# A change to a kernel

A Trainium2 kernel in raw Bass for eight cores. Each change is traced through the code before it is run; then its result is given, and at the end why.

## The inputs

The reference program's inputs, by name, type and shape, before any split over the cores:

~~~text
x: float32 [2, 512, 1024]
ctx_4096: float32 [2, 1024, 1024]
L0_attn_Wq: float32 [1024, 1024]
L0_attn_Wk: float32 [1024, 1024]
L0_attn_Wv: float32 [1024, 1024]
L0_attn_Wo: float32 [1024, 1024]
L0_xattn_x1_scale: float32 [1]
L0_xattn_x1_zp: float32 [1]
L0_xattn_x2_scale: float32 [1]
L0_xattn_x2_zp: float32 [1]
L0_ffn_gate_w: float32 [2752, 1024]
L0_ffn_up_w: float32 [2752, 1024]
L0_ffn_down_w: float32 [1024, 2752]
L0_ffn_gate_a: float32 [16, 1024]
L0_ffn_gate_b: float32 [2752, 16]
L0_ffn_up_a: float32 [16, 1024]
L0_ffn_up_b: float32 [2752, 16]
L0_ffn_down_a: float32 [16, 2752]
L0_ffn_down_b: float32 [1024, 16]
~~~

## The kernel

This version passes the check below. Parts that the changes do not touch are left out, as marked.

~~~python
import numpy as np
import concourse.bass as bass
from concourse import mybir
F32 = mybir.dt.float32
F32R = mybir.dt.float32r
BF16 = mybir.dt.bfloat16
FP16 = mybir.dt.float16
ALU = mybir.AluOpType
ACT = mybir.ActivationFunctionType
AX = mybir.AxisListType
NCORES = 8
P = 128
BATCH, SEQ, D = 2, 512, 1024
NK = D // P
KC = SEQ // P
NH, HD = 32, 32
HG = P // HD
NG = NH // HG
HALF = 512
# ... lines 20 to 26 left out
P_SCALE = 8192.0
ROUND = float(1.5 * 2 ** 23)
QMID, QMAX = 128.0, 255.0
KCH = 4
# ... lines 31 to 33 left out
DCOL = ((0, 346, 346), (346, 348, 348), (694, 346, 330))
LAST_BANKS = (2, 0, 1)
LAST_TILES = -(-LASTW // P)
SLOT = 2 * DW
# ... lines 38 to 40 left out
NATT = O0 + 4
def _ffn_chunks():
    order, gate, up, down = [], {}, {}, {}
    n = NATT
# ... lines 45 to 61 left out
NCH = NATT + len(FFN)
# ... lines 63 to 65 left out
LOW = ["G" if c < 2 or O0 <= c < NATT else "V" for c in range(NCH)]
RAW_CYCLE = ["e4", "b1", "e0", "e1", "e2", "e3", "b2", "b3", "e5", "e6", "e7", "b4", "b0"]
def raw_slot(c):
    return f"b{c % BASE_RAW}" if c < NATT else RAW_CYCLE[(c - NATT) % len(RAW_CYCLE)]
# ... lines 70 to 74 left out
QUARTERS = 4
SCORE_LAG, TURN_LAG, AV_LAG = 7, 9, 10
SUM_LAG, NORM_LAG = 13, 14
HIGH_SLOT = {O0 - 2: (4, 5, 6, 7), O0 - 1: (8, 9, 10, 11), O0: (16, 17, 18, 19), O0 + 1: (20, 21, 22, 23), O0 + 2: (24, 25, 26, 27),
             O0 + 3: (28, 29, 30, 31), O0 + 4: (32, 32, 33, 33), O0 + 5: (36, 36, 37, 37), O0 + 6: (39, 39, 40, 40)}
LOW_SLOT = {9: (4, 4, 4, 4), 10: (8, 10, 12, 14), 11: (16, 18, 20, 22), NATT: (34, 35, 36, 37),
            NATT + 1: (38, 39, 40, 40), NATT + 2: (42, 43)}
OUT_SLOT = [[32, 33, 34, 35, 37, 39, 42], [35, 36, 37, 38, 39, 40, 41]]
RESIDUAL_SLOT = [36, 38]
# ... lines 84 to 90 stand in the diff
def scored(i):
    first = i - SCORE_LAG
    return (first, first + 1) if first % 2 == 0 and 0 <= first < NH else ()
def loaded_count(c):
    users = RAW_USERS[raw_slot(c)]
    return sum(32 if K0 <= n < O0 else 16 for n in users[:users.index(c) + 1])
UNITS = [(0, 0), (0, 1), (1, 0), (1, 1), (0, 2), (0, 3), (1, 2), (1, 3)]
UNITS += [(c, t) for c in range(2, NCH) if not K0 <= c < O0 for t in range(KC if c in (4, 5) else 1)]
def used_count(c, t=None):
# ... lines 100 to 102 left out
def wait(eng, sem, count):
    if count > 0:
        eng.wait_ge(sem, count)
class Memory:
    def __init__(self, nc, start):
        self.nc, self.top = nc, start
    def new(self, name, shape, dt):
        size = int(np.prod(shape[1:])) * (2 if dt in (BF16, FP16) else 4)
        at = self.top
        self.top += -(-size // 32) * 32
        return self.nc.alloc_sbuf_tensor_at(name, shape, dt, offset=at), at
    def over(self, at, name, shape, dt):
        return self.nc.alloc_sbuf_tensor_at(name, shape, dt, offset=at)
def build_program(nc):
    x_in = nc.dram_tensor("x", (KC, P, D), F32, kind="ExternalInput").ap()
    ctx_in = nc.dram_tensor("ctx", (NK, P, D), F32, kind="ExternalInput").ap()
    tab_in = nc.dram_tensor("tab", (P, P + 2 * HD + 2 * KC * HD), F32, kind="ExternalInput").ap()
    quant_in = nc.dram_tensor("quant", (4,), F32, kind="ExternalInput").ap()
    watt = nc.dram_tensor("watt", (NATT, P, KCH, HALF), F32, kind="ExternalInput").ap()
# ... lines 122 to 124 left out
    gu_a = nc.dram_tensor("gu_a", (P, NK, R3), F32, kind="ExternalInput").ap()
# ... lines 126 to 129 left out
    xT_hi, at_region = mem.new("xT_hi", [P, NK, SEQ], F32R)
    xT_lo, _ = mem.new("xT_lo", [P, NK, SEQ], F32R)
# ... lines 132 to 140 left out
    assert at_region + 4 * SLOT * 3 <= at_region + 8 * NK * SEQ <= at_region + 4 * SLOT * 4
# ... lines 142 to 144 left out
    for i in range(BASE_RAW):
        one, at = mem.new(f"base_raw{i}", [P, SLOT], F32)
        base_raw.append(one)
        base_lo.append(mem.over(at, f"base_lo{i}", [P, SLOT], F32R))
    w_hi, _ = mem.new("w_hi", [P, NW, SLOT], F32R)
    q2, at_q2 = mem.new("q2", [P, NK, D], BF16)
# ... lines 151 to 166 left out
    a_raw = mem.over(at_pT, "a_raw", [P, NK, R3], F32)
    a_hi = mem.over(at_pT + 4 * NK * R3, "a_hi", [P, NK, R3], F32R)
    a_lo = mem.over(at_pT + 8 * NK * R3, "a_lo", [P, NK, R3], F32R)
# ... lines 170 to 173 left out
    xres, _ = mem.new("xres", [P, D], F32)
    attn, at_attn = mem.new("attn", [P, D], F32)
    xn = mem.over(at_attn, "xn", [P, D], F32)
    angles = mem.over(at_attn, "angles", [P, 2, KC, HG, HD], F32)
    sil = mem.over(at_attn, "sil", [P, HALF], F32)
    hid = mem.over(at_attn + 4 * HALF, "hid", [P, HALF], F32)
# ... lines 180 to 186 left out
    code = mem.over(at_rope_k, "code", [P, D], BF16)
    q1T = mem.over(at_rope_k + 2 * D, "q1T", [P, NK, P], BF16)
    tab, _ = mem.new("tab_sb", [P, P + 2 * HD + 2 * KC * HD], F32)
    ident_b, _ = mem.new("ident_b", [P, P], BF16)
    ones, _ = mem.new("ones", [P, P], BF16)
# ... lines 192 to 195 left out
    mv, _ = mem.new("mv", [P, KC + 2, 2], F32)
    var, _ = mem.new("var", [P, KC + 2], F32)
    dev, _ = mem.new("dev", [P, KC + 2], F32)
    rstd, _ = mem.new("rstd", [P, KC + 2], F32)
# ... lines 200 to 203 left out
    warm, _ = mem.new("warm", [P, 2], F32)
# ... lines 205 to 211 left out
    S1, Z1, S2, Z2, R1, R2, D1, D2, S12, S12D1, KDD, CSC, CBI = (scal[:, i:i + 1] for i in range(13))
    bank = [nc.alloc_psum_tensor(f"bank{i}", [P, HALF], F32) for i in range(8)]
# ... lines 214 to 223 left out
    def width(c):
        if c < NATT:
            return KCH * HALF
        kind, b, _ = FFN[c - NATT]
        return {"g": KCH * HALF, "u": KCH * HALF, "gu": KCH * 2 * LASTW}.get(kind, 2 * DW)
    def chunk_source(c):
        if c < NATT:
            return watt[c]
        kind, b, i = FFN[c - NATT]
# ... lines 233 to 235 left out
    sem = nc.alloc_semaphore
    x_loaded = [[sem(f"x_loaded{t}_{h}") for h in range(2)] for t in range(KC)]
    tab_loaded, quant_loaded = sem("tab_loaded"), sem("quant_loaded")
    c_loaded = [sem(f"c_loaded{i}") for i in range(NCR)]
    raw_loaded = {s: sem(f"raw_loaded_{s}") for s in RAW_USERS}
    a_loaded, db_loaded = sem("a_loaded"), sem("db_loaded")
    gb_loaded = [sem(f"gb_loaded{i}") for i in range(2)]
    stored = sem("stored")
    first_hi_made, w_hi_made, used = sem("first_hi_made"), sem("w_hi_made"), sem("used")
    low_made = {"V": sem("low_made_vector"), "G": sem("low_made_pool")}
    dve_seq, const_made, eps_made, scal_made = (sem(n) for n in ("dve_seq", "const_made", "eps_made", "scal_made"))
    ln_var, ln_dev, ln_rstd = sem("ln_var"), sem("ln_dev"), sem("ln_rstd")
    ln_x = [sem("ln_x_by_vector"), sem("ln_x_by_scalar")]
    x_turned, x_hi_made, x_lo_made = sem("x_turned"), sem("x_hi_made"), sem("x_lo_made")
    rope_ab, rope_c = sem("rope_ab"), sem("rope_c")
    angles_made, angles_turned, rope_k_made, keys_made, k_swapped, k_sin, k_cos, k_sum, k_hi, k_lo = (sem(n) for n in (
        "angles_made", "angles_turned", "rope_k_made", "keys_made", "k_swapped", "k_sin", "k_cos", "k_sum", "k_hi", "k_lo"))
    rope_turned, rope_hi, rope_lo = sem("rope_turned"), sem("rope_hi"), sem("rope_lo")
    v1_made, v_rest, v2_made, v3_made = (sem(n) for n in ("v1_made", "v_rest", "v2_made", "v3_made"))
    c_scaled, c_rounded, c_coded = sem("c_scaled"), sem("c_rounded"), sem("c_coded")
    score_done, max_made, exp_done = sem("score_done"), sem("max_made"), sem("exp_done")
    p_turned, p_hi_made, p_lo_made, av_done = (sem(n) for n in ("p_turned", "p_hi_made", "p_lo_made", "av_done"))
    rinv_made, o_summed, o_normed = sem("rinv_made"), sem("o_summed"), sem("o_normed")
# ... lines 259 to 266 stand in the diff
    sil_made, hid_made = sem("sil_made"), sem("hid_made")
    h_turned, h_hi_made, h_lo_made = sem("h_turned"), sem("h_hi_made"), sem("h_lo_made")
    t2_made, t2_turned, t2_hi, t2_lo, lora_done, t2_done = (sem(n) for n in ("t2_made", "t2_turned", "t2_hi", "t2_lo", "lora_done", "t2_done"))
    y_added, y_done = sem("y_added"), sem("y_done")
    X_BANK = [(6, 7), (4, 5)]
    Q_BANK = [4, 7]
    S_BANK = [4, 5]
    O_BANK = 7
    Y_BANK = [0, 1]
    P_BANK = [6, 2]
    A_BANK = 3
    C_BANK = [2, 3]
# ... lines 279 to 283 left out
    def gate_bank(b):
        return 2 * (b % 2)
    def up_bank(b):
        return 2 * (b % 2) + (b < NB - 1)
# ... lines 288 to 290 left out
    with block:
        @block.sync
        def _(sp):
            def load_chunk(c):
# ... lines 295 to 309 left out
                src = chunk_source(c)
                if K0 <= c < O0:
                    pair = c - K0
                    at = slice(2 * P * (pair % 2), 2 * P * (pair % 2 + 1))
                    for i in range(2):
                        sp.dma_start(raw(c)[:, 8 * P * i:8 * P * (i + 1)].rearrange("p (k c) -> p k c", k=KCH),
                                     watt[K0 + 2 * (pair // 2) + i][:, :, at]).then_inc(raw_loaded[s], 16)
                elif src is not None:
                    sp.dma_start(raw(c)[:, 0:width(c)], src.rearrange("p k c -> p (k c)")).then_inc(raw_loaded[s], 16)
                else:
                    _, b, i = FFN[c - NATT]
# ... lines 321 to 323 left out
            def load_context(i):
                wait(sp, c_coded, i - NCR + 1)
# ... lines 326 to 333 left out
            for t in range(KC):
                for h in range(2):
                    cols = slice(h * HALF, (h + 1) * HALF)
                    sp.dma_start((xtile[t] if t else xres)[:, cols], x_in[t][:, cols]).then_inc(x_loaded[t][h], 16)
# ... lines 338 to 357 left out
            for c in range(NATT, NCH):
                if c == after_attention:
                    sp.wait_ge(av_done, NH)
                    sp.dma_start(a_raw[:, :, :], gu_a).then_inc(a_loaded, 16)
                if c == NATT + len(RAW_CYCLE):
                    sp.wait_ge(prod_done, 2)
# ... lines 364 to 368 left out
            for i, j in enumerate(LAST_BANKS):
                at, _, n = DCOL[j]
                sp.wait_ge(y_done, i + 1)
                sp.dma_start(out[:, at:at + n], xres[:, at:at + n]).then_inc(stored, 16)
            sp.wait_ge(stored, 16 * len(DCOL))
        @block.tensor
        def _(pe):
# ... lines 376 to 392 left out
            def project(c, t, parts=(0, 1, 2)):
                kind, h, i = PROJ[c]
                dst = bank[Q_BANK[h] if kind == "q" else t][:, :]
# ... lines 396 to 399 left out
            def turn_x(t):
                for h in range(2):
                    pe.wait_ge(ln_x[t % 2], 2 * (t // 2) + h + 1)
                    wait(pe, x_lo_made, 2 * (t - 2) + h + 1 if t >= 2 else 0)
# ... lines 404 to 440 left out
            def score(pair):
# ... lines 442 to 444 left out
                wait(pe, exp_done, pair[0])
                pe.wait_ge(k_lo, g + 1)
                for n, (q, k) in enumerate(((qT_hi, kT_hi), (qT_hi, kT_lo), (qT_lo, kT_hi))):
                    for i in pair:
                        rows = slice(HD * (i % HG), HD * (i % HG + 1))
# ... lines 450 to 453 left out
            def turn_prob(i):
                pe.wait_ge(exp_done, i + 1)
                wait(pe, p_lo_made, i - 1)
# ... lines 457 to 462 left out
            def attend(i):
# ... lines 464 to 468 left out
                if i % HG == 0:
                    wait(pe, o_summed, i // HG)
                dst = bank[O_BANK][:, 3 * HD * (i % HG):3 * HD * (i % HG + 1)]
                for c in range(KC):
                    high = (pT_hi, 3 * HD)
                    low = (pT_lo, 2 * HD)
                    for part, n in ((high, low) if c == 0 else (low, high)):
                        last = pe.matmul(dst[:, 0:n], part[:, i % NPT, c * P:(c + 1) * P], vp[i // HH][:, c, i % HH, 0:n],
                                         start=(c == 0 and n == 3 * HD), stop=(c == KC - 1 and n == 3 * HD))
                last.then_inc(av_done, 1)
            def turn_attn(g):
# ... lines 480 to 482 left out
                wait(pe, a_lo_made, g)
                pe.transpose(bank[A_BANK][:, 0:P], attn[:, g * P:(g + 1) * P], ident).then_inc(a_turned, 1)
            def output_product(g, h):
# ... lines 486 to 490 left out
                    weights_hi(c)
                    weights_lo(c)
                hi, lo = weights(c, HALF)
                for part, (a, w) in enumerate(((aT_hi, hi), (aT_lo, hi), (aT_hi, lo))):
                    last = pe.matmul(bank[Y_BANK[h]][:, :], a[:, g, :], w[:, k, :], start=(g == 0 and part == 0),
                                     stop=False)
                if k == KCH - 1:
                    last.then_inc(used, 1)
# ... lines 499 to 505 stand in the diff
                    hi, lo = weights(c, HALF)
                    a, w = ((aT_hi, hi), (aT_lo, hi), (aT_hi, lo))[part]
                    last = pe.matmul(bank[Y_BANK[h]][:, :], a[:, g, :], w[:, k, :], start=False, stop=(part == 1))
                    if part == 1:
                        last.then_inc(used, 1)
            def add_residual(h):
                pe.wait_ge(x_loaded[0][h], 16)
                pe.matmul(bank[Y_BANK[h]][:, :], ident, xres[:, h * HALF:(h + 1) * HALF], start=False, stop=False)
            def column_sums(h, part):
                for k in range(KCH * part, KCH * (part + 1)):
                    last = pe.matmul(bank[S_BANK[h]][:, :], ones[:, :], q2[:, k, h * HALF:(h + 1) * HALF],
                                     start=(k == 0), stop=(k == NK - 1))
                if part == 1:
                    last.then_inc(col_done, 1)
            def keep_warm(n, idle_bank):
                for _ in range(n):
                    pe.matmul(bank[idle_bank][:, 0:P], ones[:, :], ones[:, :], start=True, stop=True)
            pe.wait_ge(const_made, 1)
            keep_warm(WARM[0], 0)
# ... lines 525 to 555 left out
            for i in range(NSLOT):
# ... lines 557 to 572 left out
                    attend(i - AV_LAG)
                if at_slot(i, NORM_LAG) is not None:
                    turn_attn(at_slot(i, NORM_LAG))
                if i == COLUMN_SLOT:
                    pe.wait_ge(c_coded, NK)
                    pe.wait_ge(exp_done, NH)
                    column_sums(0, 0)
            last_output_product(NG - 1)
            column_sums(0, 1)
# ... lines 582 to 605 stand in the diff
                for k in range(KCH):
                    last = pe.transpose(bank[4 + h][:, k * P:(k + 1) * P],
                                        xn[:, (KCH * h + k) * P:(KCH * h + k + 1) * P], ident)
                last.then_inc(x3_turned, 1)
            def lora_inputs():
                pe.wait_ge(ga_lo, 1)
                pe.wait_ge(x3_lo_made, 2)
                for n, (a, xT) in enumerate(((a_hi, x3T_hi), (a_hi, x3T_lo), (a_lo, x3T_hi))):
                    for k in range(NK):
                        last = pe.matmul(bank[6][0:R3, 0:P], a[:, k, :], xT[:, k, :],
                                         start=(n == 0 and k == 0), stop=(n == 2 and k == NK - 1))
                last.then_inc(t_done, 1)
            def gate_or_up(b, first, dst, n, parts):
                for i in range(2):
                    c = first + i
                    weights_hi(c)
                    for part in range(3):
                        if first == GATE[0] and part < 2:
                            pe.wait_ge((x3_hi_made, x3_lo_made)[part], i + 1)
                        last = product(c, dst[:, 0:n], lambda k: x3T_hi[:, KCH * i + k, :],
                                       lambda k: x3T_lo[:, KCH * i + k, :], n, i == 0, False, (part,))
# ... lines 627 to 636 left out
                for j, part in enumerate(parts):
                    last = pe.matmul(dst[:, j * m:(j + 1) * m], t_st[:, :], gb_st[b % 2][:, part, 0:m],
                                     start=False, stop=(j == len(parts) - 1))
                last.then_inc(used, 1)
            def turn_hidden(b):
                pe.wait_ge(hid_made, b + 1)
                wait(pe, h_lo_made, b)
                n = block_width(b)
                for m in range(-(-n // P)):
                    rows = min(P, n - m * P)
                    last = pe.transpose(bank[H_BANK][0:rows, m * P:(m + 1) * P], hid[:, m * P:m * P + rows], ident)
# ... lines 648 to 651 left out
            def lora_term(j):
                at, _, n = DCOL[j]
                pe.matmul(bank[L_BANK[j]][:, 0:n], t2_st[:, :], db_st[:, at:at + n],
                          start=(j == 2), stop=True).then_inc(lora_done, 1)
            def down_step(b, c, n, m, j):
# ... lines 657 to 660 left out
                at, cols, _ = DCOL[j]
                at += (m % 2) * DW
                h, w = (hT_lo if n == 1 else hT_hi), (low(c) if n == 2 else w_hi[:, c % NW, :])
                return pe.matmul(bank[D_BANK[j]][:, 0:cols], h[0:rows, b % 2, m, :], w[0:rows, at:at + cols],
# ... lines 665 to 693 left out
            for b in range(NB):
                if b >= 2:
                    pe.wait_ge(hid_made, b - 1)
# ... lines 697 to 719 left out
        def _(act):
            def split_high(c):
# ... lines 722 to 725 left out
                nc.scalar.activation(w_hi[:, c % NW, 0:width(c)], raw(c)[:, 0:width(c)], ACT.Copy).then_inc(w_hi_made, 1)
# ... lines 727 to 735 left out
            def root(k, n, m=1):
                act.wait_ge(ln_var, k)
                nc.scalar.activation(dev[:, n:n + m], mv[:, n:n + m, 1], ACT.Sqrt, bias=eps[:, :]).then_inc(ln_dev, 1)
            def normalise(t):
                act.wait_ge(ln_rstd, t // 2 + 1)
                for h in range(2):
                    cols = slice(h * HALF, (h + 1) * HALF)
                    nc.scalar.activation(xtile[t][:, cols], xtile[t][:, cols], ACT.Identity, scale=rstd[:, t:t + 1],
                                         bias=shift[:, t:t + 1]).then_inc(ln_x[1], 1)
            def x_high(t):
                for h in range(2):
                    act.wait_ge(x_turned, 2 * t + h + 1)
                    nc.scalar.activation(xT_hi[:, KCH * h:KCH * (h + 1), t * P:(t + 1) * P],
                                         bank[X_BANK[t % 2][h]][:, :].rearrange("p (k t) -> p k t", k=KCH),
                                         ACT.Copy).then_inc(x_hi_made, 1)
            def rope_high(h):
                act.wait_ge(rope_turned, h + 1)
                nc.scalar.activation(qT_hi[:, KCH * h:KCH * (h + 1), :],
                                     bank[Q_BANK[h]][:, :].rearrange("p (g t) -> p g t", g=KCH),
                                     ACT.Copy).then_inc(rope_hi, 1)
            def keys_high(g):
                act.wait_ge(k_sum, g + 1)
                wait(act, score_done, HG * (g - 1))
                nc.scalar.activation(kT_hi[:, g % 2, :], bank[g % 2][:, :], ACT.Copy).then_inc(k_hi, 1)
            def value_first(v):
                h, t = v // KC, v % KC
                act.wait_ge(used, project_count("v", h, t))
                nc.scalar.activation(vp[h][:, t, :, 0:HD],
                                     bank[t][:, :].rearrange("p (h d) -> p h d", d=HD), ACT.Copy).then_inc(v1_made, 1)
            def context_affine(i):
                act.wait_ge(c_loaded[i % NCR], 16 * (i // NCR + 1))
                nc.scalar.activation(c_raw[i % NCR][:, :], c_raw[i % NCR][:, :], ACT.Relu,
                                     scale=R2, bias=Z2).then_inc(c_scaled, 1)
            def context_code(i):
                act.wait_ge(c_rounded, i + 1)
                nc.scalar.activation(q2[:, i, :], c_raw[i % NCR][:, :], ACT.Identity, bias=unround[:, :]).then_inc(c_coded, 1)
            def exponent(i):
                act.wait_ge(max_made, i + 1)
                wait(act, p_turned, i - NPROB + 1)
                nc.scalar.activation(prob[:, i % NPROB, :], bank[S_BANK[i % 2]][:, :], ACT.Exp, bias=neg_max[:, i:i + 1],
                                     accum_out=sums[:, i:i + 1]).then_inc(exp_done, 1)
            def prob_high(i):
                act.wait_ge(p_turned, i + 1)
                wait(act, av_done, i - NPT + 1)
                nc.scalar.activation(pT_hi[:, i % NPT, :], bank[p_bank(i)][:, :], ACT.Copy,
                                     scale=P_SCALE).then_inc(p_hi_made, 1)
            def attn_high(g):
                act.wait_ge(a_turned, g + 1)
                nc.scalar.activation(aT_hi[:, g, :], bank[A_BANK][:, 0:P], ACT.Copy).then_inc(a_hi_made, 1)
            act.wait_ge(const_made, 1)
            act.wait_ge(eps_made, 1)
            nc.scalar.activation(warm[:, 0:1], warm[:, 1:2], ACT.Sqrt)
            root(1, 0, 2)
            normalise(1)
# ... lines 790 to 793 left out
            normalise(3)
            act.wait_ge(tab_loaded, 16)
            nc.scalar.activation(ident_b[:, :], ident, ACT.Copy)
            x_high(2)
            x_high(3)
            nc.scalar.activation(warm[:, 0:1], warm[:, 1:2], ACT.Exp)
# ... lines 800 to 815 left out
            for i in range(2):
                act.wait_ge(angles_turned, i + 1)
                nc.scalar.activation(rope_k[:, i, :], bank[5 + i][:, :], ACT.Copy).then_inc(rope_k_made, 1)
# ... lines 819 to 826 left out
            context_affine(NK - 1)
            context_code(NK - 2)
            context_code(NK - 1)
            rope_high(1)
            for i in range(NSLOT):
# ... lines 832 to 834 left out
                    exponent(n)
                if at_slot(i, QUARTERS - 1) is not None:
                    keys_high(at_slot(i, QUARTERS - 1))
                if at_slot(i, NORM_LAG) is not None:
                    attn_high(at_slot(i, NORM_LAG))
                for c, slots in HIGH_SLOT.items():
                    for j in range(4):
                        if i == slots[j]:
                            split_quarter(c, j)
# ... lines 844 to 858 stand in the diff
            def lora_high(b):
                n = block_width(b)
                act.wait_ge(gb_loaded[b % 2], 16 * (b // 2 + 1))
                if b < 2:
                    act.wait_ge(prod_done, 2)
                else:
# ... lines 865 to 875 stand in the diff
            nc.scalar.activation(t_st[:, :], bank[6][0:R3, 0:P], ACT.Copy).then_inc(t_hi, 1)
            lora_high(1)
            def silu(b):
# ... lines 879 to 885 stand in the diff
                    act.wait_ge(used, used_count(DOWN[b - 2] + 1))
                n = block_width(b)
                for m in range(0, n, HALF if n == HALF else P):
                    rows, cols = min(P, n - m), HALF if n == HALF else P
                    last = nc.scalar.activation(hT_hi[0:rows, b % 2, :, :].rearrange("p m t -> p (m t)")[:, m:m + cols],
                                                bank[H_BANK][0:rows, m:m + cols], ACT.Copy)
                last.then_inc(h_hi_made, 1)
            for c in range(NATT + NW, NCH + NW):
                for b in range(NB):
# ... lines 895 to 902 left out
                if c == GATE[2] + NW:
                    act.wait_ge(db_loaded, 16)
                    nc.scalar.activation(db_st[:, :], db_raw[:, :], ACT.Copy).then_inc(db_hi, 1)
            hidden_high(NB - 1)
            act.wait_ge(t2_done, 1)
            _, cols, _ = DCOL[2]
            nc.scalar.activation(t2[:, :].rearrange("p (c r) -> p c r", c=3)[:, :, 0:RANK],
                                 bank[D_BANK[2]][:, cols - RANK:cols].unsqueeze(1).broadcast_to([P, 3, RANK]),
                                 ACT.Copy).then_inc(t2_made, 1)
            act.wait_ge(t2_turned, 1)
            nc.scalar.activation(t2_st[:, :], bank[H_BANK][0:R3, 0:P], ACT.Copy).then_inc(t2_hi, 1)
        @block.gpsimd
        def _(pool):
            def split_low(c):
                if LOW[c] == "G":
                    pool.wait_ge(*high_count(c))
                    n = width(c)
                    nc.gpsimd.tensor_tensor(low(c)[:, 0:n], raw(c)[:, 0:n], w_hi[:, c % NW, 0:n].bitcast(F32),
                                            ALU.subtract).then_inc(low_made["G"], 1)
            def split_low_quarters(c):
                pool.wait_ge(*high_count(c))
                n = width(c) // 4
                for j in range(4):
                    cols = slice(j * n, (j + 1) * n)
                    last = nc.gpsimd.tensor_tensor(low(c)[:, cols], raw(c)[:, cols], w_hi[:, c % NW, cols].bitcast(F32),
                                                   ALU.subtract)
                last.then_inc(low_made["G"], 1)
            def keys_sine(g):
# ... lines 931 to 933 left out
                nc.gpsimd.tensor_tensor(k_rot[:, g % 2, :], k_rot[:, g % 2, :], rope_k[:, 1, :], ALU.mult).then_inc(k_sin, 1)
            def value_third(v):
                h, t = v // KC, v % KC
                pool.wait_ge(v2_made, v + 1)
                nc.gpsimd.tensor_tensor(vp[h][:, t, :, 2 * HD:3 * HD],
                                        rope[:, v % 4 // 2, v % 2, :].rearrange("p (h d) -> p h d", d=HD),
                                        vp[h][:, t, :, HD:2 * HD], ALU.subtract).then_inc(v3_made, 1)
# ... lines 941 to 949 left out
        def _(dve):
            links = [0]
            def link(ins):
                links[0] += 1
                ins.then_inc(dve_seq, 1)
                dve.wait_ge(dve_seq, links[0])
            def split_low(c):
                if LOW[c] == "V":
                    dve.wait_ge(*high_count(c))
                    n = width(c)
                    nc.vector.tensor_tensor(low(c)[:, 0:n], raw(c)[:, 0:n], w_hi[:, c % NW, 0:n].bitcast(F32),
                                            ALU.subtract).then_inc(low_made["V"], 1)
            def split_low_quarter(c, j):
                dve.wait_ge(*high_count(c))
                n = width(c) // 4
                cols = slice(j * n, (j + 1) * n)
                last = nc.vector.tensor_tensor(low(c)[:, cols], raw(c)[:, cols], w_hi[:, c % NW, cols].bitcast(F32), ALU.subtract)
                if j == 3:
# ... lines 968 to 979 stand in the diff
                link(nc.vector.reciprocal(rstd[:, at], dev[:, at]))
                if m == 1:
                    nc.vector.scalar_tensor_tensor(out=newt[:, at], in0=rstd[:, at], scalar=var[:, at], in1=rstd[:, at],
                                                   op0=ALU.mult, op1=ALU.mult)
                    link(nc.vector.tensor_scalar(dev[:, at], rstd[:, at], -0.5, factor, ALU.mult, ALU.mult))
                else:
                    link(nc.vector.tensor_tensor(newt[:, at], rstd[:, at], rstd[:, at], ALU.mult))
                    link(nc.vector.tensor_tensor(newt[:, at], newt[:, at], var[:, at], ALU.mult))
                    link(nc.vector.tensor_scalar(newt[:, at], newt[:, at], -0.5, 1.5, ALU.mult, ALU.add))
            def norm_scale(n, m=1):
                return nc.vector.tensor_tensor(rstd[:, n:n + m], rstd[:, n:n + m], newt[:, n:n + m], ALU.mult)
            def norm_step(n, dst):
                return nc.vector.scalar_tensor_tensor(out=dst, in0=newt[:, n:n + 1], scalar=-3.0, in1=dev[:, n:n + 1],
                                                      op0=ALU.add, op1=ALU.mult)
            def normalise(n, dst, src):
                for h in range(2):
# ... lines 996 to 1001 stand in the diff
                    dst = (slice(None), slice(KCH * h, KCH * (h + 1)), slice(t * P, (t + 1) * P))
                    nc.vector.tensor_tensor(xT_lo[dst], bank[X_BANK[t % 2][h]][:, :].rearrange("p (k t) -> p k t", k=KCH),
                                            xT_hi[dst].bitcast(F32), ALU.subtract).then_inc(x_lo_made, 1)
            def rope_products(h):
                dve.wait_ge(used, project_count("q", h, 0))
                dve.wait_ge(v3_made, KC * (h + 1))
                src = bank[Q_BANK[h]][:, :].rearrange("p (h d) -> p h d", d=HD)
                a = rope[:, h, 0, :].rearrange("p (h d) -> p h d", d=HD)
                b = rope[:, h, 1, :].rearrange("p (h d) -> p h d", d=HD)
                nc.vector.tensor_tensor(a, src, cos_q.unsqueeze(1).broadcast_to([P, HH, HD]), ALU.mult)
                half = HD // 2
                for to, frm in ((0, half), (half, 0)):
                    last = nc.vector.tensor_tensor(b[:, :, to:to + half], src[:, :, frm:frm + half],
                                                   sin_q[:, to:to + half].unsqueeze(1).broadcast_to([P, HH, half]), ALU.mult)
                last.then_inc(rope_ab, 1)
                dve.wait_ge(rope_ab, h + 1)
                nc.vector.tensor_tensor(rope[:, h, 0, :], rope[:, h, 0, :], rope[:, h, 1, :], ALU.add).then_inc(rope_c, 1)
            def rope_low(h):
                dve.wait_ge(rope_hi, h + 1)
                at = slice(KCH * h, KCH * (h + 1))
                nc.vector.tensor_tensor(qT_lo[:, at, :], bank[Q_BANK[h]][:, :].rearrange("p (g t) -> p g t", g=KCH),
                                        qT_hi[:, at, :].bitcast(F32), ALU.subtract).then_inc(rope_lo, 1)
            def keys_swap(g):
# ... lines 1025 to 1029 left out
                nc.vector.tensor_tensor(bank[g % 2][:, :], bank[g % 2][:, :], rope_k[:, 0, :], ALU.mult).then_inc(k_cos, 1)
            def keys_sum(g):
                dve.wait_ge(k_sin, g + 1)
                dve.wait_ge(k_cos, g + 1)
                nc.vector.tensor_tensor(bank[g % 2][:, :], bank[g % 2][:, :], k_rot[:, g % 2, :], ALU.add).then_inc(k_sum, 1)
            def keys_low(g):
                dve.wait_ge(k_hi, g + 1)
                nc.vector.tensor_tensor(kT_lo[:, g % 2, :], bank[g % 2][:, :], kT_hi[:, g % 2, :].bitcast(F32),
                                        ALU.subtract).then_inc(k_lo, 1)
            def value_parts(v):
# ... lines 1040 to 1042 left out
                wait(dve, v3_made, v - 3)
                if v == KC:
                    dve.wait_ge(rope_turned, 1)
                nc.vector.tensor_tensor(rest, bank[t][:, :].rearrange("p (h d) -> p h d", d=HD), vp[h][:, t, :, 0:HD],
                                        ALU.subtract).then_inc(v_rest, 1)
                dve.wait_ge(v_rest, v + 1)
                nc.vector.tensor_copy(vp[h][:, t, :, HD:2 * HD], rest).then_inc(v2_made, 1)
            def context_round(i):
                dve.wait_ge(c_scaled, i + 1)
                nc.vector.tensor_scalar(c_raw[i % NCR][:, :], c_raw[i % NCR][:, :], QMAX, ROUND,
                                        ALU.min, ALU.add).then_inc(c_rounded, 1)
# ... lines 1054 to 1057 left out
            def prob_low(i):
                dve.wait_ge(p_hi_made, i + 1)
                nc.vector.scalar_tensor_tensor(out=pT_lo[:, i % NPT, :], in0=bank[p_bank(i)][:, :], scalar=P_SCALE,
                                               in1=pT_hi[:, i % NPT, :], op0=ALU.mult, op1=ALU.subtract).then_inc(p_lo_made, 1)
            def attn_sums(g):
                dve.wait_ge(av_done, HG * (g + 1))
                nc.vector.tensor_reduce(attn[:, g * P:(g + 1) * P].rearrange("p (j d) -> p j d", d=HD),
                                        bank[O_BANK][:, 0:3 * P].rearrange("p (j c d) -> p j d c", c=3, d=HD),
                                        AX.X, ALU.add).then_inc(o_summed, 1)
            def attn_norm(g):
# ... lines 1068 to 1070 left out
                dst = attn[:, g * P:(g + 1) * P].rearrange("p (j d) -> p j d", d=HD)
                nc.vector.scalar_tensor_tensor(out=dst, in0=dst, scalar=1.0 / P_SCALE,
                                               in1=rinv[:, heads].unsqueeze(2).broadcast_to([P, HG, HD]),
                                               op0=ALU.mult, op1=ALU.mult).then_inc(o_normed, 1)
# ... lines 1075 to 1104 left out
            def attn_low(g):
                dve.wait_ge(a_hi_made, g + 1)
                nc.vector.tensor_tensor(aT_lo[:, g, :], bank[A_BANK][:, 0:P], aT_hi[:, g, :].bitcast(F32),
                                        ALU.subtract).then_inc(a_lo_made, 1)
            nc.vector.memset(warm[:, :], 1.0)
            nc.vector.memset(ones[:, :], 1.0).then_inc(const_made, 1)
# ... lines 1111 to 1113 left out
            def load_stats(t):
                for h in range(2):
                    dve.wait_ge(x_loaded[t][h], 16)
                    last = norm_stats(t, xtile[t] if t else xres, h)
                link(last)
            def tile_scales(t):
                norm_root(t // 2 + 1, t, 2)
                link(norm_scale(t, 2))
                nc.vector.tensor_tensor(shift[:, t + 1:t + 2], shift[:, t + 1:t + 2], rstd[:, t + 1:t + 2], ALU.mult).then_inc(ln_rstd, 1)
                normalise(t, xtile[t], xtile[t] if t else xres)
# ... lines 1124 to 1138 left out
            nc.vector.tensor_tensor(S12, S1, S2, ALU.mult)
            nc.vector.tensor_scalar(D1, Z1, -1.0, QMID, ALU.mult, ALU.add)
            link(nc.vector.tensor_scalar(D2, Z2, -1.0, QMID, ALU.mult, ALU.add))
            nc.vector.tensor_tensor(S12D1, S12, D1, ALU.mult)
            link(nc.vector.tensor_tensor(KDD, D1, D2, ALU.mult))
            link(nc.vector.tensor_scalar(KDD, KDD, float(D), None, ALU.mult))
# ... lines 1145 to 1169 left out
            context_round(NK - 1)
            for i in range(NSLOT):
                attention_slot(i)
            n2, n3 = KC, KC + 1
            for h in range(2):
                dve.wait_ge(used, used_count(O0 + 2 + h))
                ins = nc.vector.bn_stats(stats[:, n2, h, :], bank[Y_BANK[h]][:, :])
            link(ins)
            norm_root(3, n2, factor=R1)
# ... lines 1179 to 1189 stand in the diff
                nc.vector.tensor_scalar(code[:, cols], xn[:, cols], ROUND, ROUND + QMID,
                                        ALU.add, ALU.subtract).then_inc(coded, 1)
# ... lines 1192 to 1208 stand in the diff
                link(nc.vector.scalar_tensor_tensor(out=xres[:, cols], in0=bank[C_BANK[h]][:, :], scalar=S12, in1=xres[:, cols],
# ... lines 1210 to 1227 stand in the diff
                rows = slice(0, 32)
                nc.vector.tensor_tensor(gb_st[b % 2][rows, :, 0:n], gb_raw[b % 2][rows, :, 0:n],
                                        gb_st[b % 2][rows, :, 0:n].bitcast(F32), ALU.subtract).then_inc(gb_lo, 1)
            split_low_quarter(NATT + 2, 3)
            split_low(NATT + 3)
            lora_low(0)
            for h in range(2):
                cols = slice(h * HALF, (h + 1) * HALF)
                ins = nc.vector.tensor_scalar(xres[:, cols], xres[:, cols], KDD, None, ALU.add)
            link(ins)
            dve.wait_ge(t_hi, 1)
            nc.vector.tensor_tensor(t_st[64:R3, :], bank[6][64:R3, 0:P], t_st[64:R3, :].bitcast(F32), ALU.subtract).then_inc(t_lo, 1)
            split_low(NATT + 4)
            lora_low(1)
            def hidden(b):
                dve.wait_ge(sil_made, b + 1)
                dve.wait_ge(used, used_count(UP[b] + 1))
# ... lines 1245 to 1251 stand in the diff
                for m in range(0, n, HALF if n == HALF else P):
                    rows, cols = min(P, n - m), HALF if n == HALF else P
                    hi = hT_hi[0:rows, b % 2, :, :].rearrange("p m t -> p (m t)")[:, m:m + cols]
                    lo = hT_lo[0:rows, b % 2, :, :].rearrange("p m t -> p (m t)")[:, m:m + cols]
                    last = nc.vector.tensor_tensor(lo, bank[H_BANK][0:rows, m:m + cols], hi.bitcast(F32), ALU.subtract)
                last.then_inc(h_lo_made, 1)
            for c in range(NATT + NW, NCH + NW):
                for b in range(NB):
                    if c == UP[b] + NW + (b < NB - 1):
# ... lines 1261 to 1267 left out
                if c == GATE[2] + NW:
                    dve.wait_ge(db_hi, 1)
                    nc.vector.tensor_tensor(db_st[0:32, :], db_raw[0:32, :], db_st[0:32, :].bitcast(F32),
                                            ALU.subtract).then_inc(db_lo, 1)
# ... lines 1272 to 1274 left out
            at, _, n = DCOL[2]
            nc.vector.tensor_tensor(xres[:, at:at + n], xres[:, at:at + n], bank[D_BANK[2]][:, 0:n], ALU.add).then_inc(y_added, 1)
            dve.wait_ge(t2_hi, 1)
            nc.vector.tensor_tensor(t2_st[64:R3, :], bank[H_BANK][64:R3, 0:P], t2_st[64:R3, :].bitcast(F32), ALU.subtract).then_inc(t2_lo, 1)
            dve.wait_ge(y_added, 1)
            for i, j in enumerate(LAST_BANKS):
                at, _, n = DCOL[j]
                dve.wait_ge(lora_done, i + 1)
                nc.vector.tensor_tensor(xres[:, at:at + n], xres[:, at:at + n], bank[L_BANK[j]][:, 0:n], ALU.add).then_inc(y_done, 1)
def _arrange(inputs):
# ... lines 1285 to 1303 left out
    o["gu_a"] = np.concatenate([ga, ga, ga]).T.reshape(NK, P, R3).transpose(1, 0, 2)
    def three(w, at):
        z = np.zeros((3, 32, w.shape[1]), w.dtype)
        z[:, at:at + RANK] = w
# ... lines 1308 to 1317 left out
    for core in range(NCORES):
# ... lines 1319 to 1334 left out
~~~

## The check

Each version is built for the chip and then run in the instruction-level simulator with its race detector on. The run must end, and the outputs must be finite and agree with the reference within bounds. A version can fail by a data race, a semaphore race, a deadlock, NaN or inf, wrong values, a read of memory that it has not written, or a refusal by the build. The simulator fills memory that was never written with NaN and refuses most reads of bytes that still belong to an earlier tile. The race detector takes semaphore waits and drains, with what follows from them, as order. Queue order serves between TensorE's matmuls and transposes, except in the row-tile case below; on another engine it does not order a compute instruction's write after an earlier compute instruction's read, whatever the distance. It also counts as data races, when nothing orders them, two engines on one PSUM bank and 32-partition quadrant, reads included; two matmuls from different row tiles of one tiling mode into one bank and quadrant; and two Pool instructions in which different Q7 cores both read or both write the same 16 partitions, the cores being counted from each operand's start partition. A wait on an engine's compute instruction covers its earlier compute instructions. Most reads of SBUF or PSUM bytes last written under another tensor's name are refused, padding included.

## Change 1, to the kernel above

~~~diff
--- before.py
+++ after.py
@@ -84,7 +84,7 @@
 COLUMN_SLOT = 42
 KEY_SLOTS = QUARTERS * NG
 NSLOT = 44
-WARM = (140, 20, 65)
+WARM = (140, 20, 38)
 def at_slot(i, lag):
     n = (i - lag) // HG
     return n if (i - lag) % HG == 0 and 0 <= n < NG else None
@@ -259,8 +259,9 @@
     a_turned, a_hi_made, a_lo_made = sem("a_turned"), sem("a_hi_made"), sem("a_lo_made")
     col_done, col_made = sem("col_done"), sem("col_made")
     code_affine, code_scaled, coded = sem("code_affine"), sem("code_scaled"), sem("coded")
-    code_turned, q1_out = sem("code_turned"), [sem("q1_out0"), sem("q1_out1")]
+    code_turned, q1_out = sem("code_turned"), sem("q1_out")
     row_done, prod_done = sem("row_done"), sem("prod_done")
+    x3_scaled = sem("x3_scaled")
     x3_turned, x3_hi_made, x3_lo_made = sem("x3_turned"), sem("x3_hi_made"), sem("x3_lo_made")
     ga_hi, ga_lo, t_done, t_hi, t_lo = (sem(n) for n in ("ga_hi", "ga_lo", "t_done", "t_hi", "t_lo"))
     gb_hi, gb_lo, db_hi, db_lo = sem("gb_hi"), sem("gb_lo"), sem("db_hi"), sem("db_lo")
@@ -499,7 +500,7 @@
             def last_output_product(g):
                 pe.wait_ge(a_hi_made, g + 1)
                 k = g % KCH
-                for h, part in ((0, 0), (0, 2), (1, 0), (0, 1), (1, 2), (1, 1)):
+                for h, part in ((0, 0), (0, 2), (0, 1), (1, 0), (1, 2), (1, 1)):
                     c = O0 + 2 * (g // KCH) + h
                     if part == 1:
                         pe.wait_ge(a_lo_made, g + 1)
@@ -582,24 +583,34 @@
             column_sums(1, 0)
             column_sums(1, 1)
             keep_warm(WARM[1], 2)
-            for h in range(2):
-                pe.wait_ge(coded, h + 1)
-                for k in range(KCH):
-                    last = pe.transpose(bank[6 + h][:, :].bitcast(BF16)[:, k * P:(k + 1) * P],
-                                        code[:, (KCH * h + k) * P:(KCH * h + k + 1) * P], ident_b[:, :])
+            def turn_codes(i):
+                pe.wait_ge(coded, i + 1)
+                wait(pe, q1_out, i - 1)
+                for k in range(2 * i, 2 * i + 2):
+                    last = pe.transpose(bank[6 + i % 2][:, :].bitcast(BF16)[:, k % 2 * P:(k % 2 + 1) * P],
+                                        code[:, k * P:(k + 1) * P], ident_b[:, :])
                 last.then_inc(code_turned, 1)
-            for h in range(2):
-                for half in range(2):
-                    if h == 0:
-                        pe.wait_ge(q1_out[half], 1)
-                    if (h, half) == (0, 1):
-                        for k in range(NK):
-                            last = pe.matmul(bank[6][:, 0:2], q1T[:, k, :], ones[:, 0:2], start=(k == 0), stop=(k == NK - 1))
-                        last.then_inc(row_done, 1)
-                    for k in range(KCH * half, KCH * (half + 1)):
-                        last = pe.matmul(bank[C_BANK[h]][:, :], q1T[:, k, :], q2[:, k, h * HALF:(h + 1) * HALF],
-                                         start=(k == 0), stop=(k == NK - 1))
-                last.then_inc(prod_done, 1)
+            def code_product(i, h):
+                pe.wait_ge(q1_out, i + 1)
+                for k in range(2 * i, 2 * i + 2):
+                    last = pe.matmul(bank[C_BANK[h]][:, :], q1T[:, k, :], q2[:, k, h * HALF:(h + 1) * HALF],
+                                     start=(k == 0), stop=(k == NK - 1))
+                if i == 3:
+                    last.then_inc(prod_done, 1)
+            turn_codes(0)
+            turn_codes(1)
+            code_product(0, 0)
+            turn_codes(2)
+            code_product(0, 1)
+            turn_codes(3)
+            code_product(1, 0)
+            code_product(2, 0)
+            code_product(3, 0)
+            for k in range(NK):
+                last = pe.matmul(bank[6][:, 0:2], q1T[:, k, :], ones[:, 0:2], start=(k == 0), stop=(k == NK - 1))
+            last.then_inc(row_done, 1)
+            for i in range(1, 4):
+                code_product(i, 1)
             keep_warm(WARM[2], 7)
             for h in range(2):
                 pe.wait_ge(ln_x[0], KC + h + 1)
@@ -844,15 +855,20 @@
                 if i == NH + 9:
                     nc.scalar.activation(warm[:, 0:1], warm[:, 1:2], ACT.Sqrt)
             root(3, KC)
-            for h in range(2):
+            def column_copy(h):
                 act.wait_ge(col_done, h + 1)
                 nc.scalar.activation(colsum[:, h * HALF:(h + 1) * HALF], bank[S_BANK[h]][:, :], ACT.Copy).then_inc(col_made, 1)
+            column_copy(0)
             act.wait_ge(code_affine, 1)
             cols = slice(HALF, D)
             nc.scalar.activation(xn[:, cols], bank[Y_BANK[1]][:, :], ACT.Identity, scale=CSC, bias=CBI).then_inc(code_scaled, 1)
-            act.wait_ge(code_turned, 1)
-            nc.scalar.activation(q1T[:, 0:KCH, :], bank[6][:, :].bitcast(BF16)[:, 0:HALF].rearrange("p (k t) -> p k t", k=KCH),
-                                 ACT.Copy).then_inc(q1_out[0], 1)
+            for i in range(4):
+                act.wait_ge(code_turned, i + 1)
+                nc.scalar.activation(q1T[:, 2 * i:2 * i + 2, :],
+                                     bank[6 + i % 2][:, :].bitcast(BF16)[:, 0:2 * P].rearrange("p (k t) -> p k t", k=2),
+                                     ACT.Copy).then_inc(q1_out, 1)
+                if i == 0:
+                    column_copy(1)
             act.wait_ge(a_loaded, 16)
             nc.scalar.activation(a_hi[:, :, :], a_raw[:, :, :], ACT.Copy).then_inc(ga_hi, 1)
             split_high(NATT + 3)
@@ -865,11 +881,11 @@
                     act.wait_ge(used, used_count(UP[b - 2] + 1))
                 nc.scalar.activation(gb_st[b % 2][:, :, 0:n], gb_raw[b % 2][:, :, 0:n], ACT.Copy).then_inc(gb_hi, 1)
             root(4, KC + 1)
-            nc.scalar.activation(warm[:, 0:1], warm[:, 1:2], ACT.Silu)
             for h in range(2):
                 act.wait_ge(x3_turned, h + 1)
                 nc.scalar.activation(x3T_hi[:, KCH * h:KCH * (h + 1), :],
                                      bank[4 + h][:, :].rearrange("p (k t) -> p k t", k=KCH), ACT.Copy).then_inc(x3_hi_made, 1)
+            nc.scalar.activation(warm[:, 0:1], warm[:, 1:2], ACT.Silu)
             lora_high(0)
             split_high(NATT + 4)
             act.wait_ge(t_done, 1)
@@ -879,7 +895,10 @@
                 act.wait_ge(used, used_count(GATE[b] + 1))
                 wait(act, hid_made, b)
                 n = block_width(b)
-                nc.scalar.activation(sil[:, 0:n], bank[gate_bank(b)][:, 0:n], ACT.Silu).then_inc(sil_made, 1)
+                if b == 0:
+                    act.wait_ge(x3_scaled, 1)
+                nc.scalar.activation(sil[:, 0:n], bank[gate_bank(b)][:, 0:n], ACT.Silu,
+                                     scale=rstd[:, KC + 1:KC + 2]).then_inc(sil_made, 1)
             def hidden_high(b):
                 act.wait_ge(h_turned, b + 1)
                 if b >= 2:
@@ -968,12 +987,14 @@
                     last.then_inc(low_made["V"], 1)
             def norm_stats(n, src, h):
                 return nc.vector.bn_stats(stats[:, n, h, :], src[:, h * HALF:(h + 1) * HALF])
-            def norm_root(k, n, m=1, factor=1.0):
+            def norm_root(k, n, m=1, factor=1.0, meanwhile=None):
                 at = slice(n, n + m)
                 for i in range(n, n + m):
                     last = nc.vector.bn_aggr(mv[:, i, :], stats[:, i, :, :].rearrange("p h c -> p (h c)"))
                 last.then_inc(ln_var, 1)
                 dve.wait_ge(ln_var, k)
+                if meanwhile:
+                    meanwhile()
                 nc.vector.tensor_scalar(shift[:, at], mv[:, at, 0], -1.0, None, ALU.mult)
                 link(nc.vector.tensor_scalar(var[:, at], mv[:, at, 1], EPS, None, ALU.add))
                 dve.wait_ge(ln_dev, k)
@@ -996,6 +1017,11 @@
                     cols = slice(h * HALF, (h + 1) * HALF)
                     nc.vector.tensor_scalar(dst[:, cols], src[:, cols], mv[:, n, 0:1], rstd[:, n:n + 1],
                                             ALU.subtract, ALU.mult).then_inc(ln_x[0], 1)
+            def centre(n, dst, src):
+                for h in range(2):
+                    cols = slice(h * HALF, (h + 1) * HALF)
+                    nc.vector.tensor_scalar(dst[:, cols], src[:, cols], mv[:, n, 0:1], None,
+                                            ALU.subtract).then_inc(ln_x[0], 1)
             def x_low(t):
                 for h in range(2):
                     dve.wait_ge(x_hi_made, 2 * t + h + 1)
@@ -1179,11 +1205,11 @@
             link(norm_step(n2, CSC))
             nc.vector.scalar_tensor_tensor(out=CBI, in0=shift[:, n2:n2 + 1], scalar=CSC, in1=Z1,
                                            op0=ALU.mult, op1=ALU.add).then_inc(code_affine, 1)
-            for h in range(2):
-                cols = slice(h * HALF, (h + 1) * HALF)
-                if h == 0:
-                    dve.wait_ge(code_affine, 1)
-                    link(nc.vector.tensor_scalar(xn[:, cols], bank[Y_BANK[0]][:, :], CSC, CBI, ALU.mult, ALU.add))
+            dve.wait_ge(code_affine, 1)
+            for i in range(4):
+                cols = slice(i * HALF // 2, (i + 1) * HALF // 2)
+                if i < 2:
+                    link(nc.vector.tensor_scalar(xn[:, cols], bank[Y_BANK[0]][:, cols], CSC, CBI, ALU.mult, ALU.add))
                 else:
                     dve.wait_ge(code_scaled, 1)
                 link(nc.vector.tensor_scalar(xn[:, cols], xn[:, cols], 0.0, QMAX, ALU.max, ALU.min))
@@ -1192,17 +1218,9 @@
             for h in range(2):
                 cols = slice(h * HALF, (h + 1) * HALF)
                 dve.wait_ge(col_made, h + 1)
-                if h == 1:
-                    dve.wait_ge(code_turned, 2)
-                    nc.vector.tensor_copy(q1T[:, KCH:NK, :],
-                                          bank[7][:, :].bitcast(BF16)[:, 0:HALF].rearrange("p (k t) -> p k t", k=KCH)
-                                          ).then_inc(q1_out[1], 1)
                 ins = nc.vector.scalar_tensor_tensor(out=xres[:, cols], in0=colsum[:, cols], scalar=S12D1, in1=bank[Y_BANK[h]][:, :],
                                                      op0=ALU.mult, op1=ALU.add)
             link(ins)
-            dve.wait_ge(ga_hi, 1)
-            nc.vector.tensor_tensor(a_lo[:, :, :], a_raw[:, :, :], a_hi[:, :, :].bitcast(F32),
-                                    ALU.subtract).then_inc(ga_lo, 1)
             for h in range(2):
                 cols = slice(h * HALF, (h + 1) * HALF)
                 dve.wait_ge(prod_done, h + 1)
@@ -1210,18 +1228,20 @@
                                                     op0=ALU.mult, op1=ALU.add))
                 ins = norm_stats(n3, xres, h)
             link(ins)
-            norm_root(4, n3)
-            link(norm_step(n3, rstd[:, n3:n3 + 1]))
-            normalise(n3, xn, xres)
-            dve.wait_ge(row_done, 1)
-            link(nc.vector.tensor_scalar(KDD, bank[6][:, 0:1], D2, KDD, ALU.mult, ALU.add))
-            link(nc.vector.tensor_scalar(KDD, KDD, S12, None, ALU.mult))
-            split_low_quarter(NATT + 2, 2)
+            norm_root(4, n3, meanwhile=lambda: centre(n3, xn, xres))
+            norm_step(n3, rstd[:, n3:n3 + 1]).then_inc(x3_scaled, 1)
             for h in range(2):
                 dve.wait_ge(x3_hi_made, h + 1)
                 dst = (slice(None), slice(KCH * h, KCH * (h + 1)))
                 nc.vector.tensor_tensor(x3T_lo[dst], bank[4 + h][:, :].rearrange("p (k t) -> p k t", k=KCH),
                                         x3T_hi[dst].bitcast(F32), ALU.subtract).then_inc(x3_lo_made, 1)
+            dve.wait_ge(ga_hi, 1)
+            nc.vector.tensor_tensor(a_lo[:, :, :], a_raw[:, :, :], a_hi[:, :, :].bitcast(F32),
+                                    ALU.subtract).then_inc(ga_lo, 1)
+            dve.wait_ge(row_done, 1)
+            link(nc.vector.tensor_scalar(KDD, bank[6][:, 0:1], D2, KDD, ALU.mult, ALU.add))
+            link(nc.vector.tensor_scalar(KDD, KDD, S12, None, ALU.mult))
+            split_low_quarter(NATT + 2, 2)
             def lora_low(b):
                 n = block_width(b)
                 dve.wait_ge(gb_hi, b + 1)
@@ -1245,7 +1265,8 @@
                 wait(dve, h_turned, b)
                 n = block_width(b)
                 at = 0 if b < NB - 1 else n
-                nc.vector.tensor_tensor(hid[:, 0:n], sil[:, 0:n], bank[up_bank(b)][:, at:at + n], ALU.mult).then_inc(hid_made, 1)
+                nc.vector.scalar_tensor_tensor(out=hid[:, 0:n], in0=bank[up_bank(b)][:, at:at + n], scalar=rstd[:, KC + 1:KC + 2],
+                                               in1=sil[:, 0:n], op0=ALU.mult, op1=ALU.mult).then_inc(hid_made, 1)
             def hidden_low(b):
                 dve.wait_ge(h_hi_made, b + 1)
                 n = block_width(b)
~~~

### Trace

1. The hunks in diff order:
- WARM[2] goes from 65 to 38.
- `q1_out` becomes one semaphore, and `x3_scaled` is new.
- `last_output_product` changes its (h, part) order on banks 0 and 1.
- PE codes: four quarter turns on banks 6/7, products on banks 2/3, row sums on bank 6.
- ACT: `column_copy` is split around the four q1T copies.
- ACT: the Silu warm-up moves after the x3 high parts.
- `silu` gains a `rstd` scale and a wait.
- `norm_root` gains `meanwhile`, and `centre` is new.
- DVE codes: four quarters. DVE's q1T copy is removed, and `ga_lo`, KDD and one weight quarter move behind `x3_lo_made`.
- `hidden` multiplies by `rstd`.

2. Output order. Part 1 is now third for h=0 and sixth for h=1. Each waits `a_lo_made` g+1, carries `stop=(part == 1)` and increments `used`, h=0 first. The sum in each bank has the same three terms.

3. DVE code quarters. i=0: cols 0:256; i=1: 256:512; both read bank 0 directly. i=2 and 3 cover 512:1024 of `xn`, which ACT wrote before `code_scaled`. The affine and clamp writes are linked. `coded` reaches 4, and turn i waits i+1. Bank 0 is read by DVE while ACT reads bank 1, so those differ.

4. Do the turns collide with ACT's copies? Trips 0 and 1 write banks 6 and 7 with no `q1_out` wait. Trip 2 writes bank 6 after `q1_out` >= 1, the copy of trip 0. Trip 3 writes bank 7 after >= 2. Each turn fills 256 bf16 slots and ACT copies 256. The earlier users of banks 6 and 7 on DVE precede `coded`, and `prob_low` itself waited for `p_hi_made`. The reuse is ordered.

5. Products and row sums. `code_product(i,h)` waits `q1_out` i+1 and uses k=2i, 2i+1. For h=0 i runs 0,1,2,3; for h=1 0, then 1,2,3. Start is at k=0 and stop at k=7. `prod_done` rises after (3,0), then after (3,1). The row sums write bank 6 after `q1_out` >= 4, so ACT has finished there. `keep_warm(38, 7)` follows the same wait, and no DVE copy of bank 7 remains.

6. Does the ACT order deadlock? ACT: column 0, `code_affine`, `code_scaled`, copy 0, column 1, copies 1 to 3. DVE needs `code_scaled` for quarters 2 and 3, and `col_made` only after all four. PE finishes `col_done` 2 before the first turn. No cycle appears among these.

7. `centre`. It runs after `ln_var` 4 and writes `xn` twice, raising `ln_x[0]` from KC=4 to 6, which PE's `KC + h + 1` waits expect. Earlier DVE reads of `xn` end in `coded`, then PE, ACT, PE and `prod_done` 2, which DVE has waited for. So the write of `xn` is ordered. `None` as second scalar is a form already printed with one operation.

8. The deferred scale. Centred x3 feeds both the gate/up products and the LoRA product through `t_st`; both are linear, so one per-row factor remains. `silu` multiplies the gate by `rstd` on input; the Trainium skill's ScalarE page gives func(scale * in + bias) with a per-partition pointer scale. `hidden` multiplies up by `rstd` then by `sil`. `norm_step(n3, ...)` increments `x3_scaled`; ACT waits it at b=0, and DVE's `hidden` follows `sil_made`. Values agree algebraically.

9. The moved DVE block. The new order is: `x3_lo_made` to 2, `a_lo` with `ga_lo` to 1, then `dve.wait_ge(row_done, 1)` and `link(nc.vector.tensor_scalar(KDD, bank[6][:, 0:1], D2, KDD, ...))`. Which PE instruction next writes bank 6? `lora_inputs`: `pe.matmul(bank[6][0:R3, 0:P], a_hi ...)`, guarded by exactly `pe.wait_ge(ga_lo, 1)` and `pe.wait_ge(x3_lo_made, 2)`. Before the change the KDD read preceded both the last `x3_lo_made` increment and its wait, so the guard covered it. Now both increments lie in front of the read. The guard no longer covers it.

10. Does another wait lie between? The call of `lora_inputs` is in omitted lines. `gate_or_up` for GATE[0] has the x3 waits on its products, so it is the first FFN product; its closing LoRA matmuls read `t_st`, which ACT makes from bank 6 after `t_done`. So `lora_inputs` must be issued before the end of the gate of block 0. That gate uses chunks `first` and `first + 1`; if these are NATT and NATT+1, their low parts are made in slots 34 to 40, long before the KDD read. The first DVE increment after KDD that PE could use for weights is quarter 3 of NATT+2, of the next pair. `gb_lo` of block 0 also comes after KDD, but its PE wait is not printed; if it stood before the call it would close this. `lora_inputs` itself does not have it.

11. The effect. DVE reads all partitions of bank 6, column 0; PE writes rows 0:R3, columns 0:128, in the same quadrants. The read is unordered with the write. The Trainium skill's PSUM page says two engines on one bank and quadrant at once collide, and an early matmul would also replace the row sum. The detector reports unordered accesses without needing a wrong value.

12. Remaining places. `split_low_quarter(NATT + 2, 2)` still precedes quarter 3. The x3 turns into banks 4 and 5 follow DVE's waits on `col_made` 2 through `ln_x`, so column copies are complete. `xres` is rewritten with KDD after several links following `centre`'s read.

13. Weighing. The other changed paths close on printed waits. The bank 6 read of KDD against `lora_inputs` stays open, save for an unprinted earlier wait. The forecast is a data race on bank 6.

Verdict before the run: it fails with a data race (chance of passing: 27 in 100).

### Result

The version failed with a data race.

~~~text
PsumBankConflict: PSUM bank conflict (core 0): PE WRITE(bank6) and the earlier DVE READ(bank6) both use PSUM bank 6, partitions 0-31, and nothing orders them: the earlier instruction is DVE instruction #286 and engine PE is only synchronized with DVE instructions through #285.
Prior Instruction I-3939 : DVE TensorScalarPtr wait:S[row_done]>=1 out=[dt.float32@scal_128_set+10:[[13, 128], [1, 1]]] in=[dt.float32@bank6_set:[[512, 128], [1, 1]], dt.float32@scal_128_set+7:[[13, 128], [1, 1]], dt.float32@scal_128_set+10:[[13, 128], [1, 1]]] op0=AluOpType.mult reverse0=False op1=AluOpType.add reverse1=False apply_transpose=False is_tensor_scalar_addr=False is_scalar_tensor_tensor=False is_tensor_tensor_scan=False negate_second_output=False  update:S[dve_seq]++1
Current Instruction I-1878 :  PE Matmult wait:S[x3_lo_made]>=2 out=[dt.float32@bank6_set:[[512, 96], [1, 128]]] in=[dt.float32r@x3T_hi_90_set:[[1024, 128], [1, 128]], dt.float32r@a_hi_103_set:[[768, 128], [1, 96]]] start_tensor_calc=True stop_tensor_calc=False tile_size=(128, 128) tile_position=(0, 0) 
~~~

## Trying a fix

Step 9 found it: DVE #286 (I-3939) is the KDD read of bank 6, and the `lora_inputs` matmul I-1878 knows DVE only through #285. The repair can put that read before an increment PE waits for; `ga_lo` serves, without delaying `x3_lo_made`.

~~~diff
--- before.py
+++ after.py
@@ -1236,10 +1236,10 @@
                 nc.vector.tensor_tensor(x3T_lo[dst], bank[4 + h][:, :].rearrange("p (k t) -> p k t", k=KCH),
                                         x3T_hi[dst].bitcast(F32), ALU.subtract).then_inc(x3_lo_made, 1)
+            dve.wait_ge(row_done, 1)
+            link(nc.vector.tensor_scalar(KDD, bank[6][:, 0:1], D2, KDD, ALU.mult, ALU.add))
+            link(nc.vector.tensor_scalar(KDD, KDD, S12, None, ALU.mult))
             dve.wait_ge(ga_hi, 1)
             nc.vector.tensor_tensor(a_lo[:, :, :], a_raw[:, :, :], a_hi[:, :, :].bitcast(F32),
                                     ALU.subtract).then_inc(ga_lo, 1)
-            dve.wait_ge(row_done, 1)
-            link(nc.vector.tensor_scalar(KDD, bank[6][:, 0:1], D2, KDD, ALU.mult, ALU.add))
-            link(nc.vector.tensor_scalar(KDD, KDD, S12, None, ALU.mult))
             split_low_quarter(NATT + 2, 2)
             def lora_low(b):
~~~

The KDD read now precedes the instruction that raises `ga_lo`, and `lora_inputs` waits for that before writing bank 6. No count changes. `row_done` comes before the second `prod_done` on PE, which DVE has already waited for, so no deadlock arises. A second fault, hidden until now in left-out lines or in the deferred scale, remains the main risk, but the printed paths close. Chance of passing: 88 in 100.

The patched version passed the check.

The run confirms that placing the KDD read before the instruction that raises `ga_lo` orders it ahead of the `lora_inputs` matmuls; the patched version was not run on a chip. The patch cures the fault and adds no semaphore or count. It gives up one freedom: `a_lo`, and `lora_inputs` behind it, now follow both linked KDD updates. The rest of the change stays, and the printed lines show no other place to mend.

## Why change 1 failed

The deciding rule is the check's own: a wait on an engine's compute instruction covers its earlier compute instructions, not later ones. Before the change KDD stood ahead of the loop that raises `x3_lo_made`, so PE's wait for 2 covered the read.

A chip could be harmed too (not run), if the two accesses overlap. The Trainium skill's PSUM page says a TensorE write beside a VectorE read in one bank and quadrant raises `PSUM_COLLISION` and mostly corrupts the read.

The trace in hindsight. Step 9 decided it, and it holds. Recounted: turn waits -1 and 0 (both no wait), then 1 and 2 on `q1_out`; `ln_x[0]` from 4 to 6; quarters of 256 columns; slots 34 to 40 for NATT and NATT+1.

Step 10 rested on left-out lines, for the call of `lora_inputs` and the chunk numbers of GATE[0], and kept open an unseen wait such as one on `gb_lo`. The message settles that: nothing orders the pair. The patched version keeps the rest of the change and passes, so the check finds no second fault in it.

To carry over. When a read of a PSUM bank is moved later on its engine, find the bank's next writer and any other engine's next access to that bank and quadrant, reads included, and check that each is ordered after an increment raised by the moved read or by a later compute instruction or drain of that engine. A wait of that later access, an earlier wait on its engine or a chain of waits can give that order, if the count waited for includes the increment.
